# A change to a kernel

A Trainium2 kernel in raw Bass. Each change is traced through the code before it is run; then its result is given, and at the end why.

## The inputs

From the reference program:

~~~python
kernel_name = 'mk_seq_preln_d2_jaxref_r4_7e42b8'
~~~

The reference program's inputs, by name, type and shape:

~~~text
L0_attn_x: float32 [8, 1024, 256]
L0_attn_w_qkv: float32 [256, 768]
L0_attn_w_out: float32 [256, 256]
L0_ffn_proj: float32 [256, 16]
L0_ffn_C1: float32 [16, 128]
L0_ffn_Win1: float32 [257, 128]
L0_ffn_Wout1: float32 [1024, 128]
L0_ffn_C2: float32 [16, 128]
L0_ffn_Win2: float32 [1025, 128]
L0_ffn_Wout2: float32 [256, 128]
L1_attn_Wq_down: float32 [256, 1024]
L1_attn_Wk_down: float32 [256, 1024]
L1_attn_Wv_down: float32 [256, 1024]
L1_attn_Wq_up_c: float32 [64, 8]
L1_attn_Wq_up_e: float32 [64, 8]
L1_attn_Wk_up_c: float32 [64, 8]
L1_attn_Wk_up_e: float32 [64, 8]
L1_attn_Wv_up: float32 [64, 16]
L1_attn_Wc: float32 [256, 256]
L1_ffn_Ws1: float32 [256, 128]
L1_ffn_Ws2: float32 [128, 256]
L1_ffn_W1: float32 [8, 256, 128]
L1_ffn_W2: float32 [8, 128, 256]
L1_ffn_Wr: float32 [256, 8]
~~~

## The kernel

This version passes the check below. Parts that the changes do not touch are left out, as marked.

~~~python
import concourse.bass as bass
from concourse import mybir
from concourse.alu_op_type import AluOpType as ALU
from contextlib import ExitStack
F32 = mybir.dt.float32
BF16 = mybir.dt.bfloat16
ACT = mybir.ActivationFunctionType
AX = mybir.AxisListType
P = 128
BANK = 512
LN_EPS = 1e-5
NEG = -1.0e30
LOWEST = -3.0e38
B, T, D = 8, 1024, 256
H = 16
DH = D // H
TT = T // P
KD = D // P
NC = T // BANK
TPC = TT // NC
L = 64
E0, R, O = 16, 128, 1024
OC = O // P
NE, FE = 8, 128
HG = 4
NG = H // HG
MH = P // DH
SCALE = DH ** -0.5
NP = 3
ROWS_A = DH * 2 * NP
ROWS_S = ROWS_A + DH
ROWS = ROWS_S + NP
STACK_DMAS = 5
NBUF = 3
PBUF = 4
LAG = 2
EARLY_BANKS = (0, 1, 2, 3, 4, 5)
PROJ_BANKS = (0, 1, 2)
FFN_BANKS = (0, 1, 2, 3)
S_BANKS = (3, 4, 5)
O_BANKS = (6, 7)
def score_parts(i):
    return [(p, min(BANK, P * (i + 1) - BANK * p)) for p in range(NC) if P * (i + 1) > BANK * p]
def query_range(j, c):
    return max(P * j, BANK * c), BANK * (c + 1)
def key_tiles(c):
    return range(TPC * (c + 1))
def score_keys(g, c):
    tiles = list(reversed(range(TPC * c, TPC * (c + 1))))
    pairs = [(i, h) for h in range(HG) for i in tiles] if g == c == 0 else [(i, h) for i in tiles for h in range(HG)]
    return [("s", g, c, i, h, p) for i, h in pairs for p, _ in score_parts(i)]
def woven(main, others):
    def work(item):
        kind, *key = item
        if kind == "s":
            g, c, i, h, p = key
            return dict(score_parts(i))[p] + 60
        if kind == "st":
            g, c, j, h = key
            a, z = query_range(j, c)
            return z - a
        if kind == "pv":
            g, c, j = key
            a, z = query_range(j, c)
            return HG * (z - a)
        return {"v": 2000, "qk": 2000}.get(kind, 0)
    whole, part = sum(map(work, main)), sum(map(work, others))
    order, others, passed, given = [], list(others), 0, 0
    for item in main:
        while others and given * whole <= passed * part:
            order.append(others.pop(0))
            given += work(order[-1])
        order.append(item)
        passed += work(item)
    return order + others
def attention_order():
    units = [(g, c) for g in range(NG) for c in range(NC)]
    def scores(*which):
        items, turn = [], []
        for u in which:
            keys = score_keys(*u)
            items += keys[:2] + turn + keys[2:] + [("mx", *u)]
            turn = [("mt", *u)]
        return items, turn
    def steps(which):
        items = []
        for u in which:
            for j in key_tiles(u[1]):
                items += [("st", *u, j, h) for h in range(HG // 2)]
                held.append(("pv", *u, j))
                if len(held) > LAG:
                    items.append(held.pop(0))
                items += [("st", *u, j, h) for h in range(HG // 2, HG)]
                if u != units[0] and j == LAG - 1:
                    items.append(("o", *units[units.index(u) - 1]))
                if u == units[1] and j < 4:
                    items += split(("swap", "add", "rest", "last")[j], 1)
                if u != units[0] and j == TPC - 1:
                    items.append(("nm", *units[units.index(u) - 1]))
        return items
    def split(stage, c):
        return [(stage, 1, c, w) for w in range(2)]
    held = []
    values = [("v", tp) for tp in range(TT // 2)]
    others = [("qk", 1, c, w) for c in range(NC) for w in range(2)]
    first, turn = scores(units[0])
    order = values[:2] + woven(first, values[2:])
    second = score_keys(*units[1])
    order += second[:2] + turn + woven(others, second[2:8]) + split("swap", 0)
    order += woven(steps(units[:1]), second[8:16] + split("add", 0) + second[16:24] + split("rest", 0)
                   + second[24:] + [("mx", *units[1])] + split("last", 0))
    later, turn = scores(*units[2:])
    later = later[:2] + [("mt", *units[1])] + later[2:]
    lead = len(score_keys(*units[2])) + 2
    order += later[:lead]
    among, rest = steps(units[1:-2]), steps(units[-2:-1])
    order += woven(among, later[lead:] + turn) + rest + steps(units[-1:])
    return order + held + [("o", *units[-1]), ("nm", *units[-1])]
def plan_banks():
    place, used, before = {}, [0] * 8, {}
    def put(key, bank):
        place[key] = (bank, used[bank])
        used[bank] += 1
    turn = 0
    def ring(banks, *key):
        nonlocal turn
        put(key, banks[turn % len(banks)])
        turn += 1
    for l in range(2):
        for c in range(NC):
            for kd in range(KD):
                ring(EARLY_BANKS, "xt", 2 * l, c, kd)
            for w in range(2):
                ring(EARLY_BANKS, "qk", l, 0, c, w)
        for kind, *key in ORDER:
            if kind in ("v", "qk"):
                ring(PROJ_BANKS, kind, l, *key)
        before[l] = list(used)
        for c in range(NC):
            for kd in range(KD):
                ring(PROJ_BANKS, "yt", l, c, kd)
        for tp in range(TT // 2):
            ring(PROJ_BANKS, "ao", l, tp)
        for c in range(NC):
            for kd in range(KD):
                ring(FFN_BANKS, "xt", 2 * l + 1, c, kd)
        if l == 0:
# ... lines 148 to 155 left out
            for c in range(NC):
# ... lines 157 to 159 left out
                for tp in range(TPC // 2):
                    ring(FFN_BANKS, "fo", c, tp)
        else:
            ring(FFN_BANKS, "route")
            put(("any",), 4)
            for experts in ([NE], range(NE)):
                units = [(e, c) for e in experts for c in range(NC)]
                for u in range(len(units) + 1):
                    if u < len(units):
                        ring(FFN_BANKS, "he", *units[u])
                    if u:
                        for tp in range(TPC // 2):
                            ring(FFN_BANKS, "eo", *units[u - 1], tp)
    return place, before
ORDER = attention_order()
def plan_scores():
    index, t_index, step_index, diagonal_index, unit_index = {}, {}, {}, {}, {}
    for l in range(2):
        for kind, *key in ORDER:
            if kind in ("s", "mt", "nm"):
                index[(kind, l, *key)] = len(index)
            elif kind == "st":
                g, c, j, h = key
                t_index[l, g, c, j, h] = len(t_index)
                if h == 0:
                    step_index[l, g, c, j] = len(step_index)
                    if j // TPC == c:
                        diagonal_index[l, g, c, j] = len(diagonal_index)
                    if j == 0:
                        unit_index[l, g, c] = len(unit_index)
    return index, t_index, step_index, diagonal_index, unit_index
def transformer_kernel(nc, x_d, w_qkv_d, w_out_d, proj_d, c1_d, win1_d, wout1_d, c2_d, win2_d, wout2_d,
                       wqd_d, wkd_d, wvd_d, wquc_d, wque_d, wkuc_d, wkue_d, wvu_d, wc_d,
                       ws1_d, ws2_d, w1_d, w2_d, wr_d, cos_d, sin_d, kidx_d, out_d):
    place, before_scores = plan_banks()
    sidx, tidx, step_of, diagonal_of, unit_of = plan_scores()
    ctx = ExitStack()
    with ctx:
        def sb(name, shape, dt=F32):
            return ctx.enter_context(nc.sbuf_tensor(name, shape, dt))
# ... lines 200 to 203 left out
        y, yT = xn, xnT
        parts = sb("parts", [P, 2, 2, NP, T], BF16)
        stk = sb("stk", [P, NBUF, 2, HG, T], BF16)
        probs = sb("probs", [P, PBUF, HG, BANK])
        vaug = sb("vaug", [P, TT, H, DH + 1])
        oT = sb("oT", [P, T])
        mx = sb("mx", [P, HG, TT, 2])
# ... lines 211 to 268 left out
        ps = ctx.enter_context(nc.psum_tensor("ps", [P, 8 * BANK], F32))
# ... lines 270 to 273 left out
        def sem(name):
            return ctx.enter_context(nc.semaphore(name))
# ... lines 276 to 286 left out
        ln_var = sem("ln_var")
        ln_rstd = sem("ln_rstd")
        xn_ready = sem("xn_ready")
        part0_ready = sem("part0_ready")
        rest_ready = sem("rest_ready")
        part1_ready = sem("part1_ready")
        parts_ready = sem("parts_ready")
        swap_ready = sem("swap_ready")
        rotated_ready = sem("rotated_ready")
        gmax_ready = sem("gmax_ready")
        flag_ready = sem("flag_ready")
        rope_ready = sem("rope_ready")
        stk_loaded = [[sem(f"stk_loaded{b}_{h}") for h in range(HG)] for b in range(NBUF)]
        m_loaded = sem("m_loaded")
        s_full = sem("s_full")
        s_drained = sem("s_drained")
        mx_ready = sem("mx_ready")
        st_full = sem("st_full")
        exp_done = sem("exp_done")
        p_ready = sem("p_ready")
        pv_done = sem("pv_done")
        o_drained = sem("o_drained")
        ent_var = sem("ent_var")
        ent_rstd = sem("ent_rstd")
        delta_ready = sem("delta_ready")
        sqrt_ready = sem("sqrt_ready")
# ... lines 313 to 319 left out
        act_chain = sem("act_chain")
        last = dve_chain = sem("dve_chain")
        pass_sems = range(first.num, last.num + 1)
        def arrived(eng, *key):
            b, n = place[key]
            eng.wait_ge(full[b], n + 1)
            return bank[b]
        def begin_pass(eng, b):
            eng.wait_ge(next_pass, b + 1)
            eng.sem_inc(begun, 1)
        def buffer_of(e, c):
            return (NC * (0 if e == NE else e + 1) + c) % 4
        def read_out(*key):
            return drained[place[key][0]]
        block = ctx.enter_context(nc.Block())
        @block.sync
        def _(sp):
            loads = [
                (wqkv[0][:], w_qkv_d.rearrange("(k p) n -> p k n", p=P)),
                (wo[0][:], w_out_d.rearrange("(k p) n -> p k n", p=P)),
                (down[:, 0], wqd_d.rearrange("(k p) n -> p k n", p=P)),
                (down[:, 1], wkd_d.rearrange("(k p) n -> p k n", p=P)),
                (down[:, 2], wvd_d.rearrange("(k p) n -> p k n", p=P)),
                (wo1_s, wout1_d.rearrange("(o p) r -> p o r", p=P)),
                (wo2_s, wout2_d.rearrange("(o p) r -> p o r", p=P)),
                (projw[:], proj_d.rearrange("(k p) n -> p k n", p=P)),
                (c12[:, 0], c1_d), (c12[:, 1], c2_d),
                (win1[:], win1_d[0:D, :].rearrange("(k p) r -> p k r", p=P)),
# ... lines 348 to 356 left out
            for e in range(NE):
                loads.append((w1[:, e], w1_d[e].rearrange("(k p) f -> p k f", p=P)))
                loads.append((w2[:, e], w2_d[e]))
            half = DH // 2
            for r in range(2):
                rows = slice(L * r, L * (r + 1))
                loads += [(up[rows, 0, 0:half], wquc_d), (up[rows, 0, half:DH], wque_d),
                          (up[rows, 1, 0:half], wkuc_d), (up[rows, 1, half:DH], wkue_d),
                          (up[rows, 2], wvu_d)]
            sp.dma_start(x_in[:], x_d[0].rearrange("(t p) d -> p t d", p=P)).then_inc(x_loaded, 16)
            for dst, src in loads:
                sp.dma_start(dst, src).then_inc(w_loaded, 16)
            sp.wait_ge(w_loaded, 16 * len(loads))
            sp.sem_inc(w_const, 1)
            sp.sem_inc(stored, 16)
            sp.wait_ge(part_done, 4)
            sp.sem_clear(pass_sems)
            sp.sem_inc(next_pass, 1)
            def load_stack(l, g):
                m, buf = g // 2, g % NBUF
                sp.wait_ge(parts_ready, 8 * l + 4 * (m + 1))
                if NG * l + g >= NBUF:
                    done = NG * l + g - NBUF
                    sp.wait_ge(st_full, tidx[done // NG, done % NG, NC - 1, TT - 1, HG - 1] + 1)
                for h in range(HG):
                    rows = slice(DH * ((g % 2) * HG + h), DH * ((g % 2) * HG + h + 1))
                    ends = parts[rows, m].rearrange("d w p t -> d (w p) t")[:, 0:2 * NP:2 * NP - 1, :]
                    for t in range(2):
                        block = slice(DH * NP * t, DH * NP * (t + 1))
                        k = parts[rows, m, 1, t:t + 1, :].broadcast_to([DH, NP, T])
                        sp.dma_start(stk[block, buf, 0, h, :], parts[rows, m, 0, :, :]).then_inc(stk_loaded[buf][h], 16)
                        sp.dma_start(stk[block, buf, 1, h, :], k).then_inc(stk_loaded[buf][h], 16)
                    sp.dma_start(stk[ROWS_A:ROWS_S, buf, :, h, :], ends).then_inc(stk_loaded[buf][h], 16)
            def load_max(l, g, c):
                sp.wait_ge(s_drained, sidx["mt", l, g, c] + 1)
                sp.dma_start(stk[ROWS_S:ROWS, g % NBUF, 0, :, BANK * c:BANK * (c + 1)], mT[:]).then_inc(m_loaded, 16)
            with sp.Fori(0, B) as b:
                for l in range(2):
                    load_stack(l, 0)
                    load_stack(l, 1)
                    for c in range(NC):
                        load_max(l, 0, c)
                    load_max(l, 1, 0)
                    load_stack(l, 2)
                    load_max(l, 1, 1)
                    load_max(l, 2, 0)
                    load_stack(l, 3)
                    load_max(l, 2, 1)
                    for c in range(NC):
                        load_max(l, 3, c)
                    if l == 0:
                        for tp in range(TT // 2):
                            bk, n = place["ao", 0, tp]
                            sp.wait_ge(drained[bk], n + 1)
                        sp.dma_start(x_in[:], x_d[(b + 1) % B].rearrange("(t p) d -> p t d", p=P)).then_inc(x_loaded, 16)
                sp.wait_ge(x_done, 1)
                sp.dma_start(out_d[b].rearrange("(t p) d -> p t d", p=P), x[:]).then_inc(stored, 16)
                sp.wait_ge(part_done, 4)
                sp.sem_clear(pass_sems)
                sp.sem_inc(next_pass, 1)
            sp.wait_ge(stored, 16 * (B + 1))
            sp.wait_ge(x_loaded, 16 * (B + 1))
        @block.tensor
        def _(pe):
            def claim(*key):
                b, n = place[key]
                if n:
                    pe.wait_ge(drained[b], n)
                return bank[b], full[b]
            def in_sbuf(*key):
                b, n = place[key]
                pe.wait_ge(drained[b], n + 1)
            pe.wait_ge(w_const, 2)
            unit = 0
            def setup_bank():
                nonlocal unit
                if unit >= 4:
                    pe.wait_ge(w_drained, unit - 3)
                unit += 1
                return bank[(unit - 1) % 4]
# ... lines 437 to 464 left out
            def transposed_x(s, c):
                pe.wait_ge(xn_ready, NC * s + c + 1)
                for kd in range(KD):
                    pt, done = claim("xt", s, c, kd)
                    for i in range(TPC):
                        ins = pe.transpose(pt[:, P * i:P * (i + 1)], xn[:, TPC * c + i, P * kd:P * (kd + 1)], ident[:])
                    ins.then_inc(done, 1)
            def need_xT(s, c):
                for kd in range(KD):
                    in_sbuf("xt", s, c, kd)
            def project_qk(l, m, c, w):
                pt, done = claim("qk", l, m, c, w)
                for kd in range(KD):
                    ins = pe.matmul(pt, wqkv[l][:, kd, D * w + P * m:D * w + P * (m + 1)],
                                    xnT[:, kd, BANK * c:BANK * (c + 1)], start=kd == 0, stop=kd == KD - 1)
                ins.then_inc(done, 1)
            def by_token(pt, left, right, tiles, n_k):
                for i, t in enumerate(tiles):
                    for kd in range(n_k):
                        ins = pe.matmul(pt[:, D * i:D * (i + 1)], left(kd, t), right(kd), start=kd == 0, stop=kd == n_k - 1)
                return ins
            def score_unit(l, g, c, i, h, p, width):
                n, buf = sidx["s", l, g, c, i, h, p], g % NBUF
                if n >= len(S_BANKS):
                    pe.wait_ge(s_drained, n - len(S_BANKS) + 1)
                out = s_bank[n % len(S_BANKS)][:, 0:width]
                lhsT = stk[0:ROWS_S, buf, 0, h, P * i:P * (i + 1)]
                diagonal = BANK * p + width == P * (i + 1)
                ins = pe.matmul(out, lhsT, stk[0:ROWS_S, buf, 1, h, BANK * p:BANK * p + width], start=True, stop=not diagonal)
                if diagonal:
                    ins = pe.matmul(out[:, width - P:width], ident_b[:], mask_b[:], start=False, stop=True)
                ins.then_inc(s_full, 1)
            def score(l, g, c, i, h, p):
                if i == TPC - 1:
                    stack_ready(l, g, h)
                score_unit(l, g, c, i, h, p, dict(score_parts(i))[p])
            def stack_ready(l, g, h):
                uses = 1 + (g >= NBUF) + l * (1 + (g % NBUF + NBUF < NG))
                pe.wait_ge(stk_loaded[g % NBUF][h], STACK_DMAS * 16 * uses)
            def max_rows(l, g, c):
                n = sidx["mt", l, g, c]
                pe.wait_ge(s_drained, n - len(S_BANKS) + 1)
                pe.wait_ge(mx_ready, unit_of[l, g, c] + 1)
                rows = s_bank[n % len(S_BANKS)][0:NP * HG, 0:BANK // 2].bitcast(BF16)
                for i in range(TPC):
                    ins = pe.transpose(rows[:, P * i:P * (i + 1)], mparts[:, i].rearrange("q p h -> q (p h)"), ident_b[:])
                ins.then_inc(s_full, 1)
            def normalise(l, g, c):
                n = sidx["nm", l, g, c]
                pe.wait_ge(s_drained, n - len(S_BANKS) + 1)
                pe.wait_ge(o_drained, unit_of[l, g, c] + 1)
                for i in range(TPC):
                    t = TPC * c + i
                    ins = pe.transpose(s_bank[n % len(S_BANKS)][:, P * i:P * (i + 1)], oT[:, P * t:P * (t + 1)], ident[:])
                ins.then_inc(s_full, 1)
            def scores_t(l, g, c, j, h):
                n, buf = tidx[l, g, c, j, h], g % NBUF
                if j == 0 and h == 0:
                    pe.wait_ge(m_loaded, 16 * (unit_of[l, g, c] + 1))
                if n >= len(st_bank):
                    pe.wait_ge(exp_done, n - len(st_bank) + 1)
                a, z = query_range(j, c)
                pe.matmul(st_bank[n % len(st_bank)][:, a - BANK * c:z - BANK * c], stk[0:ROWS, buf, 1, h, P * j:P * (j + 1)],
                          stk[0:ROWS, buf, 0, h, a:z], start=True, stop=True).then_inc(st_full, 1)
            def weigh_values(l, g, c, j):
                if j // TPC == c:
                    pe.wait_ge(p_ready, HG * (diagonal_of[l, g, c, j] + 1))
                else:
                    pe.wait_ge(exp_done, tidx[l, g, c, j, HG - 1] + 1)
                if j == 0 and unit_of[l, g, c] >= NC:
                    pe.wait_ge(o_drained, unit_of[l, g, c] - NC + 1)
                a, z = query_range(j, c)
                for h in range(HG):
                    ins = pe.matmul(o_bank[c][32 * h:32 * h + DH + 1, a - BANK * c:z - BANK * c],
                                    vaug[:, j, HG * g + h, :], probs[:, step_of[l, g, c, j] % PBUF, h, a - BANK * c:z - BANK * c],
                                    start=j == 0, stop=j == TPC * (c + 1) - 1)
                ins.then_inc(pv_done, 1)
            def banks_read(l, banks):
                for b in banks:
                    if before_scores[l][b]:
                        pe.wait_ge(drained[b], before_scores[l][b])
            def attention(l):
                for c in range(NC):
                    transposed_x(2 * l, c)
                    need_xT(2 * l, c)
                    for w in range(2):
                        project_qk(l, 0, c, w)
                first = set()
                for kind, *key in ORDER:
                    if kind not in first:
                        banks_read(l, {"s": S_BANKS + O_BANKS, "st": PROJ_BANKS}.get(kind, ()))
                        first.add(kind)
                    if kind == "qk":
                        project_qk(l, *key)
                    elif kind == "v":
                        tp, = key
                        pt, done = claim("v", l, tp)
                        by_token(pt, lambda kd, t: xnT[:, kd, P * t:P * (t + 1)], lambda kd: wqkv[l][:, kd, 2 * D:3 * D],
                                 (2 * tp, 2 * tp + 1), KD).then_inc(done, 1)
                    elif kind == "s":
                        score(l, *key)
                    elif kind == "mt":
                        max_rows(l, *key)
                    elif kind == "st":
                        scores_t(l, *key)
                    elif kind == "pv":
                        if key[2] == 0 and key[0] == 0:
                            for tp in range(TT // 2):
                                in_sbuf("v", l, tp)
                        weigh_values(l, *key)
                    elif kind == "nm":
                        normalise(l, *key)
                pe.wait_ge(exp_done, tidx[l, NG - 1, NC - 1, TT - 1, HG - 1] + 1)
                pe.wait_ge(s_drained, sidx["nm", l, NG - 1, NC - 1] + 1)
                for c in range(NC):
                    for kd in range(KD):
# ... lines 581 to 616 left out
                def hidden(c, o):
                    pt, done = claim("hid", c, o)
                    pe.matmul(pt, wout1T[:, P * o:P * (o + 1)], z1[c], start=True, stop=True).then_inc(done, 1)
# ... lines 620 to 647 left out
                def up_unit(e, c):
                    pt, done = claim("he", e, c)
                    for kd in range(KD):
                        ins = pe.matmul(pt, w1[:, e, kd, :], xnT[:, kd, BANK * c:BANK * (c + 1)], start=kd == 0, stop=kd == KD - 1)
                    ins.then_inc(done, 1)
                def down_unit(e, c):
                    in_sbuf("he", e, c)
                    for tp in range(TPC // 2):
                        pt, done = claim("eo", e, c, tp)
                        by_token(pt, lambda kd, t: hq[buffer_of(e, c)][:, P * t:P * (t + 1)], lambda kd: w2[:, e, :],
                                 (2 * tp, 2 * tp + 1), 1).then_inc(done, 1)
                def experts(which):
                    units = [(e, c) for e in which for c in range(NC)]
                    for u in range(len(units) + 1):
                        if u < len(units):
                            up_unit(*units[u])
                        if u:
                            down_unit(*units[u - 1])
# ... lines 666 to 681 left out
        def _(act):
            unit = 0
            def setup_copy(dst, n=BANK):
                nonlocal unit
                act.wait_ge(w_full, unit + 1)
                src = bank[unit % 4][:, 0:n]
                if len(dst.shape) == 3:
                    src = src.rearrange("p (a n) -> p a n", a=dst.shape[1])
                act.activation(dst, src, ACT.Copy).then_inc(w_drained, 1)
                unit += 1
# ... lines 692 to 705 left out
            def copy_xT(name, s, c, kd):
                pt = arrived(act, name, s, c, kd)
                act.activation(xnT[:, kd, BANK * c:BANK * (c + 1)], pt, ACT.Copy).then_inc(read_out(name, s, c, kd), 1)
            def copy_q(l, m, c, w):
                u = 4 * m + 2 * c + w
                pt = arrived(act, "qk", l, m, c, w)
                act.activation(qf[u], pt, ACT.Copy).then_inc(read_out("qk", l, m, c, w), 1)
            def part0(l, m, c, w):
                u = 4 * m + 2 * c + w
                bk, k = place["qk", l, m, c, w]
                if l == 0 and m == 0:
                    src = arrived(act, "qk", l, m, c, w)
                elif l == 0:
                    src = qf[u]
                    act.wait_ge(drained[bk], k + 1)
                else:
                    src = qs[u]
                    act.wait_ge(rope_ready, u + 1)
                act.activation(parts[:, m, w, 0, BANK * c:BANK * (c + 1)], src, ACT.Copy).then_inc(part0_ready, 1)
            def part1(l, m, c, w):
                u = 4 * m + 2 * c + w
                act.wait_ge(rest_ready, 8 * l + u + 1)
                act.activation(parts[:, m, w, 1, BANK * c:BANK * (c + 1)], qf[u], ACT.Copy).then_inc(part1_ready, 1)
            def copy_v(l, tp):
                pt = arrived(act, "v", l, tp)
                act.activation(vaug[:, 2 * tp:2 * tp + 2, :, 0:DH], pt.rearrange("p (t h d) -> p t h d", t=2, h=H),
                               ACT.Copy).then_inc(read_out("v", l, tp), 1)
            def weights(l, g, c, j, h):
                step, n = step_of[l, g, c, j], tidx[l, g, c, j, h]
                if h == 0 and step >= PBUF:
                    act.wait_ge(pv_done, step - PBUF + 1)
                a, z = query_range(j, c)
                act.wait_ge(st_full, n + 1)
                act.activation(probs[:, step % PBUF, h, a - BANK * c:z - BANK * c], st_bank[n % len(st_bank)][:, a - BANK * c:z - BANK * c],
                               ACT.Exp, scale=SCALE).then_inc(exp_done, 1)
            def copy_o(l, g, c):
                u = unit_of[l, g, c]
                act.wait_ge(pv_done, step_of[l, g, c, TPC * (c + 1) - 1] + 1)
                if u >= NC:
                    key = ("nm", l, g - 1, c) if g else ("nm", l - 1, NG - 1, c)
                    act.wait_ge(s_drained, sidx[key] + 1)
                act.activation(oT[:, BANK * c:BANK * (c + 1)], o_bank[c], ACT.Copy).then_inc(o_drained, 1)
            def attention(l):
                for c in range(NC):
                    for kd in range(KD):
                        copy_xT("xt", 2 * l, c, kd)
                    for step in ([copy_q] if l else []) + [part0, part1]:
                        for w in range(2):
                            step(l, 0, c, w)
                for kind, *key in ORDER:
                    if kind == "v":
                        copy_v(l, *key)
                    elif kind == "qk":
                        copy_q(l, *key)
                    elif kind == "add":
                        part0(l, *key)
                    elif kind == "rest":
                        part1(l, *key)
                    elif kind == "st":
                        weights(l, *key)
                    elif kind == "o":
                        copy_o(l, *key)
                for c in range(NC):
# ... lines 769 to 799 left out
                def experts(which):
                    for e in which:
                        for c in range(NC):
                            u = NC * (0 if e == NE else e + 1) + c
                            pt = arrived(act, "he", e, c)
                            if u >= 4:
                                act.wait_ge(hq_ready, u - 3)
                            act.activation(hr[buffer_of(e, c)], pt, ACT.Relu).then_inc(relu_ready, 1)
# ... lines 808 to 820 left out
        def _(pool):
            n = 0
            def done(ins):
                nonlocal n
                n += 1
                ins.then_inc(act_chain, 1)
                pool.wait_ge(act_chain, n)
            done(pool.memset(ident[:], 0.0))
            done(pool.memset(ident_b[:], 0.0))
            done(pool.memset(mask_b[:], 0.0))
            done(pool.memset(neg_half[:], -0.5))
            for t in (ident, ident_b):
                done(pool.affine_select(out=t[:], in_=t[:], compare_op=ALU.not_equal, fill=1.0, base=0,
                                        pattern=[[-1, P]], channel_multiplier=1))
            pool.affine_select(out=mask_b[:], in_=mask_b[:], compare_op=ALU.is_ge, fill=NEG, base=0,
                               pattern=[[-1, P]], channel_multiplier=1).then_inc(w_const, 1)
            pool.drain().then_inc(part_done, 1)
            def inverse_root(s):
                for c in range(NC):
                    pool.wait_ge(ln_var, NC * s + c + 1)
                    tiles = slice(TPC * c, TPC * (c + 1))
                    pool.tensor_tensor(rstd[:, tiles], veps[:, tiles], neg_half[:, tiles], ALU.pow).then_inc(ln_rstd, 1)
            def rotated(m, c, w):
                u = 4 * m + 2 * c + w
                bk, k = place["qk", 1, m, c, w]
                pool.wait_ge(drained[bk], k + 1)
                if u >= 6:
                    pool.wait_ge(rope_ready, u - 1)
                cols = slice(BANK * c, BANK * (c + 1))
                pool.tensor_tensor(qc[u], qf[u], cos[:, cols], ALU.mult).then_inc(rotated_ready, 1)
                pool.wait_ge(swap_ready, u + 1)
                pool.tensor_tensor(qs[u], qs[u], sin[:, cols], ALU.mult).then_inc(rotated_ready, 1)
            def attention(l):
                inverse_root(2 * l)
                if l:
                    for c in range(NC):
                        for w in range(2):
                            rotated(0, c, w)
                for kind, *key in ORDER:
                    if kind == "swap" and l:
                        rotated(*key)
                    if kind != "st" or key[2] // TPC != key[1]:
                        continue
                    g, c, j, h = key
                    pool.wait_ge(exp_done, tidx[l, g, c, j, h] + 1)
                    diag = probs[:, step_of[l, g, c, j] % PBUF, h, P * j - BANK * c:P * (j + 1) - BANK * c]
                    pool.affine_select(out=diag, in_=diag, compare_op=ALU.is_ge, fill=0.0, base=0,
                                       pattern=[[1, P]], channel_multiplier=-1).then_inc(p_ready, 1)
            with pool.Fori(0, B) as b:
                begin_pass(pool, b)
                attention(0)
                inverse_root(1)
                pool.wait_ge(ent_var, 1)
                pool.tensor_tensor(zsm[:, 2, :], zsm[:, 1, :], neg_half[:], ALU.pow).then_inc(ent_rstd, 1)
                attention(1)
                inverse_root(3)
                pool.drain().then_inc(part_done, 1)
        @block.vector
        def _(dve):
            links = 0
            def link(ins):
                nonlocal links
                links += 1
                ins.then_inc(dve_chain, 1)
                dve.wait_ge(dve_chain, links)
            dve.memset(vaug[:], 1.0)
            dve.memset(mx[:], LOWEST)
            dve.wait_ge(w_drained, 21)
            for buf in range(NBUF):
# ... lines 890 to 893 left out
            def row_statistics(s, c, src):
                tiles = range(TPC * c, TPC * (c + 1))
                for t in tiles:
                    ins = dve.bn_stats(st6[:, t, :], src[:, t, :])
                link(ins)
                for t in tiles:
                    ins = dve.bn_aggr(mv[:, t, :], st6[:, t, :])
                link(ins)
                cs = slice(TPC * c, TPC * (c + 1))
                dve.tensor_scalar(veps[:, cs], mv[:, cs, 1], LN_EPS, None, ALU.add).then_inc(ln_var, 1)
            def normalised(s, c, src):
                dve.wait_ge(ln_rstd, NC * s + c + 1)
                for t in range(TPC * c, TPC * (c + 1)):
                    ins = dve.tensor_scalar(xn[:, t, :], src[:, t, :], mv[:, t, 0:1], rstd[:, t:t + 1],
                                            ALU.subtract, ALU.mult)
                ins.then_inc(xn_ready, 1)
            def swap_pairs(l, m, c, w):
                if l == 0:
                    return
                u = 4 * m + 2 * c + w
                bk, k = place["qk", l, m, c, w]
                dve.wait_ge(drained[bk], k + 1)
                if u >= 6:
                    dve.wait_ge(rest_ready, 8 + u - 1)
                dve.stream_shuffle(qs[u], qf[u], [i ^ 1 for i in range(32)]).then_inc(swap_ready, 1)
            def rotate(l, m, c, w):
                if l == 0:
                    return
                u = 4 * m + 2 * c + w
                dve.wait_ge(rotated_ready, 2 * u + 2)
                dve.tensor_tensor(qs[u], qs[u], qc[u], ALU.add).then_inc(rope_ready, 1)
            def rest(l, m, c, w):
                u = 4 * m + 2 * c + w
                bk, k = place["qk", l, m, c, w]
                src = qs[u] if l else qf[u]
                dve.wait_ge(part0_ready, 8 * l + u + 1)
                if l == 0 and m == 0:
                    src = arrived(dve, "qk", l, m, c, w)
                dve.tensor_tensor(qf[u], src, parts[:, m, w, 0, BANK * c:BANK * (c + 1)], ALU.subtract).then_inc(rest_ready, 1)
                if l == 0 and m == 0:
                    dve.wait_ge(rest_ready, u + 1)
                    dve.sem_inc(drained[bk], 1)
            def part2(l, m, c, w):
                u = 4 * m + 2 * c + w
                dve.wait_ge(part1_ready, 8 * l + u + 1)
                cols = slice(BANK * c, BANK * (c + 1))
                dve.tensor_tensor(parts[:, m, w, 2, cols], qf[u], parts[:, m, w, 1, cols], ALU.subtract).then_inc(parts_ready, 1)
            def maximum(l, g, c, i, h, p, width):
                n = sidx["s", l, g, c, i, h, p]
                dve.wait_ge(s_full, n + 1)
                dve.tensor_reduce(mx[:, h, i, p:p + 1], s_bank[n % len(S_BANKS)][:, 0:width], AX.X, ALU.max).then_inc(s_drained, 1)
            def split_max(l, g, c):
                dve.wait_ge(s_drained, sidx["s", l, *score_keys(g, c)[-1][1:]] + 1)
                tiles = mx[:, :, TPC * c:TPC * (c + 1), :]
                link(dve.tensor_reduce(negm[:].rearrange("q i h -> q h i"), tiles, AX.X, ALU.max, negate=True))
                link(dve.tensor_copy(mparts[:, :, 0], negm[:]))
                link(dve.tensor_tensor(negr[:], negm[:], mparts[:, :, 0], ALU.subtract))
                link(dve.tensor_copy(mparts[:, :, 1], negr[:]))
                dve.tensor_tensor(mparts[:, :, 2], negr[:], mparts[:, :, 1], ALU.subtract).then_inc(mx_ready, 1)
            def max_rows(l, g, c):
                n = sidx["mt", l, g, c]
                dve.wait_ge(s_full, n + 1)
                if unit_of[l, g, c]:
                    dve.wait_ge(m_loaded, 16 * unit_of[l, g, c])
                rows = s_bank[n % len(S_BANKS)][0:NP * HG, 0:BANK // 2].bitcast(BF16)
                dve.tensor_copy(mT[:], rows).then_inc(s_drained, 1)
            def normalise(l, g, c):
                n = sidx["nm", l, g, c]
                dve.wait_ge(s_full, n + 1)
                dve.wait_ge(s_drained, n)
                src = s_bank[n % len(S_BANKS)].rearrange("q (t h v) -> q t h v", t=TPC, h=HG)
                link(dve.reciprocal(rec[:], src[:, :, :, DH]))
                dst = y[:, TPC * c:TPC * (c + 1), HG * DH * g:HG * DH * (g + 1)].rearrange("q t (h d) -> q t h d", h=HG)
                w = rec[:].rearrange("q t (h a) -> q t h a", a=1).broadcast_to([P, TPC, HG, DH])
                dve.tensor_tensor(dst, src[:, :, :, 0:DH], w, ALU.mult).then_inc(s_drained, 1)
            def add_to_x(tiles, pt, base, key):
                dve.tensor_tensor(x[:, tiles, :], pt.rearrange("p (t d) -> p t d", t=2), base[:, tiles, :], ALU.add)\
                    .then_inc(read_out(*key), 1)
            def settled(*keys):
                for key in keys:
                    bk, k = place[key]
                    dve.wait_ge(drained[bk], k + 1)
            def attention(l, src, pass_index):
                if l == 0:
                    for c in range(NC):
                        row_statistics(0, c, src)
                for c in range(NC):
                    normalised(2 * l, c, src)
                for c in range(NC):
                    for step in (swap_pairs, rotate, rest, part2):
                        for w in range(2):
                            step(l, 0, c, w)
                for kind, *key in ORDER:
                    if kind == "mx":
                        split_max(l, *key)
                    elif kind == "mt":
                        max_rows(l, *key)
                    elif kind == "nm":
                        normalise(l, *key)
                    elif kind == "s":
                        maximum(l, *key, dict(score_parts(key[2]))[key[4]])
                    elif kind == "swap":
                        swap_pairs(l, *key)
                    elif kind == "add":
                        rotate(l, *key)
                    elif kind == "rest":
                        rest(l, *key)
                    elif kind == "last":
                        part2(l, *key)
                if l == 0:
                    dve.wait_ge(stored, 16 * pass_index + 16)
                for c in range(NC):
                    pairs = range(TPC // 2 * c, TPC // 2 * (c + 1))
                    for tp in pairs:
                        pt = arrived(dve, "ao", l, tp)
                        add_to_x(slice(2 * tp, 2 * tp + 2), pt, src, ("ao", l, tp))
                    settled(*[("ao", l, tp) for tp in pairs])
                    row_statistics(2 * l + 1, c, x)
                for c in range(NC):
                    normalised(2 * l + 1, c, x)
            def entmax():
                def wide(v):
                    return v.rearrange("p (t a) -> p t a", a=1).broadcast_to([P, TT, E0])
                def every(v):
                    return v.rearrange("p (a k) -> p a k", a=1).broadcast_to([P, TT, E0])
# ... lines 1019 to 1053 left out
                link(dve.tensor_tensor(zt[:], zt[:], every(kidx[:, 1, :]), ALU.add))
                dve.tensor_scalar(zt[:], zt[:], 1e-34, None, ALU.max).then_inc(delta_ready, 1)
                dve.wait_ge(sqrt_ready, 1)
                tau = cum[:, 2, 0:TT, :]
# ... lines 1058 to 1066 left out
            def gated(pt, bias, key, c, n, dst, src_key):
                settled((key, c))
                dve.scalar_tensor_tensor(dst, pt, bias[:, 0:1], gsb[2 * c + n], ALU.add, ALU.mult).then_inc(read_out(*src_key), 1)
            def first_ffn():
                entmax()
# ... lines 1072 to 1082 left out
            def second_ffn():
# ... lines 1084 to 1098 left out
                def square(e, c):
                    u = NC * (0 if e == NE else e + 1) + c
                    dve.wait_ge(relu_ready, u + 1)
                    pt = arrived(dve, "he", e, c)
                    dve.scalar_tensor_tensor(hq[buffer_of(e, c)], pt, 0.0, hr[buffer_of(e, c)], ALU.max, ALU.mult)\
                        .then_inc(hq_ready, 1)
                    dve.wait_ge(hq_ready, u + 1)
                    dve.sem_inc(read_out("he", e, c), 1)
                def experts(which):
                    units = [(e, c) for e in which for c in range(NC)]
                    for u in range(len(units) + 1):
# ... lines 1110 to 1114 left out
                        for tp in range(TPC // 2):
# ... lines 1116 to 1123 left out
                            dve.scalar_tensor_tensor(x[:, t + 1, :], pt[:, D:2 * D], gate[:, t + 1, e:e + 1], x[:, t + 1, :],
                                                     ALU.mult, ALU.add).then_inc(read_out(*key), 1)
                pt = arrived(dve, "any")
                link(dve.tensor_reduce(flag[:], pt[0:1, 0:P], AX.X, ALU.max))
# ... lines 1128 to 1143 left out
_INS = ['L0_attn_x', 'L0_attn_w_qkv', 'L0_attn_w_out', 'L0_ffn_proj', 'L0_ffn_C1', 'L0_ffn_Win1', 'L0_ffn_Wout1',
# ... lines 1145 to 1147 left out
def rope_tables():
    import numpy as np
    half = DH // 2
    inv = (1.0 / np.float32(10000.0) ** (np.arange(0, half, 2, dtype=np.float32) / np.float32(half))).astype(np.float32)
    freqs = np.arange(T, dtype=np.float32)[:, None] * inv[None, :]
    emb = np.concatenate((freqs, freqs), axis=-1).T
    cos = np.ones((DH, T), np.float32)
    sin = np.zeros((DH, T), np.float32)
    cos[half:] = np.cos(emb)
    sin[half:] = np.sin(emb)
    sin[half::2] *= -1.0
    return np.tile(cos, (MH, 1)), np.tile(sin, (MH, 1))
def kernel(**inputs):
# ... lines 1161 to 1170 left out
    args = [nc.dram_tensor(name, a.shape, mybir.dt.from_np(a.dtype), kind="ExternalInput").ap() for name, a in arrays.items()]
    out = nc.dram_tensor("out", (B, T, D), F32, kind="ExternalOutput").ap()
# ... lines 1173 to 1176 left out
~~~

## The check

Each version is built for the chip and then run in the instruction-level simulator with its race detector on. The run must end, and the outputs must be finite and agree with the reference within bounds. A version can fail by a data race, a semaphore race, a deadlock, NaN or inf, wrong values, a read of memory that it has not written, or a refusal by the build. The simulator fills memory that was never written with NaN and refuses most reads of bytes that still belong to an earlier tile.

## Change 1, to the kernel above

~~~diff
--- before.py
+++ after.py
@@ -33,6 +33,7 @@
 STACK_DMAS = 5
 NBUF = 3
 PBUF = 4
+TURN = 4
 LAG = 2
 EARLY_BANKS = (0, 1, 2, 3, 4, 5)
 PROJ_BANKS = (0, 1, 2)
@@ -73,13 +74,13 @@
         order.append(item)
         passed += work(item)
     return order + others
-def attention_order():
+def attention_order(l):
     units = [(g, c) for g in range(NG) for c in range(NC)]
     def scores(*which):
         items, turn = [], []
         for u in which:
             keys = score_keys(*u)
-            items += keys[:2] + turn + keys[2:] + [("mx", *u)]
+            items += keys[:TURN] + turn + keys[TURN:] + [("mx", *u)]
             turn = [("mt", *u)]
         return items, turn
     def steps(which):
@@ -93,24 +94,25 @@
                 items += [("st", *u, j, h) for h in range(HG // 2, HG)]
                 if u != units[0] and j == LAG - 1:
                     items.append(("o", *units[units.index(u) - 1]))
-                if u == units[1] and j < 4:
-                    items += split(("swap", "add", "rest", "last")[j], 1)
+                if u == units[1] and j < len(late):
+                    items += split(late[j], 1)
                 if u != units[0] and j == TPC - 1:
                     items.append(("nm", *units[units.index(u) - 1]))
         return items
     def split(stage, c):
         return [(stage, 1, c, w) for w in range(2)]
     held = []
+    late = ("swap", "add", "rest", "last") if l else ("rest", "last")
     values = [("v", tp) for tp in range(TT // 2)]
     others = [("qk", 1, c, w) for c in range(NC) for w in range(2)]
     first, turn = scores(units[0])
     order = values[:2] + woven(first, values[2:])
     second = score_keys(*units[1])
-    order += second[:2] + turn + woven(others, second[2:8]) + split("swap", 0)
+    order += second[:TURN] + turn + woven(others, second[TURN:8]) + split("swap", 0)
     order += woven(steps(units[:1]), second[8:16] + split("add", 0) + second[16:24] + split("rest", 0)
-                   + second[24:] + [("mx", *units[1])] + split("last", 0))
+                   + second[24:] + [("mx", *units[1])] + split("last", 0) + ([] if l else split("add", 1)))
     later, turn = scores(*units[2:])
-    later = later[:2] + [("mt", *units[1])] + later[2:]
+    later = later[:TURN] + [("mt", *units[1])] + later[TURN:]
     lead = len(score_keys(*units[2])) + 2
     order += later[:lead]
     among, rest = steps(units[1:-2]), steps(units[-2:-1])
@@ -132,7 +134,7 @@
                 ring(EARLY_BANKS, "xt", 2 * l, c, kd)
             for w in range(2):
                 ring(EARLY_BANKS, "qk", l, 0, c, w)
-        for kind, *key in ORDER:
+        for kind, *key in ORDER[l]:
             if kind in ("v", "qk"):
                 ring(PROJ_BANKS, kind, l, *key)
         before[l] = list(used)
@@ -171,11 +173,11 @@
                         for tp in range(TPC // 2):
                             ring(FFN_BANKS, "eo", *units[u - 1], tp)
     return place, before
-ORDER = attention_order()
+ORDER = [attention_order(l) for l in range(2)]
 def plan_scores():
     index, t_index, step_index, diagonal_index, unit_index = {}, {}, {}, {}, {}
     for l in range(2):
-        for kind, *key in ORDER:
+        for kind, *key in ORDER[l]:
             if kind in ("s", "mt", "nm"):
                 index[(kind, l, *key)] = len(index)
             elif kind == "st":
@@ -297,6 +299,7 @@
         flag_ready = sem("flag_ready")
         rope_ready = sem("rope_ready")
         stk_loaded = [[sem(f"stk_loaded{b}_{h}") for h in range(HG)] for b in range(NBUF)]
+        first_loaded = [sem(f"first_loaded{h}") for h in range(HG)]
         m_loaded = sem("m_loaded")
         s_full = sem("s_full")
         s_drained = sem("s_drained")
@@ -332,6 +335,17 @@
         def read_out(*key):
             return drained[place[key][0]]
         block = ctx.enter_context(nc.Block())
+        def load_head(eng, l, g, h):
+            m, buf = g // 2, g % NBUF
+            loaded = stk_loaded[buf][h] if g else first_loaded[h]
+            rows = slice(DH * ((g % 2) * HG + h), DH * ((g % 2) * HG + h + 1))
+            ends = parts[rows, m].rearrange("d w p t -> d (w p) t")[:, 0:2 * NP:2 * NP - 1, :]
+            for t in range(2):
+                block = slice(DH * NP * t, DH * NP * (t + 1))
+                k = parts[rows, m, 1, t:t + 1, :].broadcast_to([DH, NP, T])
+                eng.dma_start(stk[block, buf, 0, h, :], parts[rows, m, 0, :, :]).then_inc(loaded, 16)
+                eng.dma_start(stk[block, buf, 1, h, :], k).then_inc(loaded, 16)
+            eng.dma_start(stk[ROWS_A:ROWS_S, buf, :, h, :], ends).then_inc(loaded, 16)
         @block.sync
         def _(sp):
             loads = [
@@ -373,20 +387,13 @@
             sp.sem_clear(pass_sems)
             sp.sem_inc(next_pass, 1)
             def load_stack(l, g):
-                m, buf = g // 2, g % NBUF
+                m = g // 2
                 sp.wait_ge(parts_ready, 8 * l + 4 * (m + 1))
                 if NG * l + g >= NBUF:
                     done = NG * l + g - NBUF
                     sp.wait_ge(st_full, tidx[done // NG, done % NG, NC - 1, TT - 1, HG - 1] + 1)
-                for h in range(HG):
-                    rows = slice(DH * ((g % 2) * HG + h), DH * ((g % 2) * HG + h + 1))
-                    ends = parts[rows, m].rearrange("d w p t -> d (w p) t")[:, 0:2 * NP:2 * NP - 1, :]
-                    for t in range(2):
-                        block = slice(DH * NP * t, DH * NP * (t + 1))
-                        k = parts[rows, m, 1, t:t + 1, :].broadcast_to([DH, NP, T])
-                        sp.dma_start(stk[block, buf, 0, h, :], parts[rows, m, 0, :, :]).then_inc(stk_loaded[buf][h], 16)
-                        sp.dma_start(stk[block, buf, 1, h, :], k).then_inc(stk_loaded[buf][h], 16)
-                    sp.dma_start(stk[ROWS_A:ROWS_S, buf, :, h, :], ends).then_inc(stk_loaded[buf][h], 16)
+                for h in range(HG // 2 if g == 0 else HG):
+                    load_head(sp, l, g, h)
             def load_max(l, g, c):
                 sp.wait_ge(s_drained, sidx["mt", l, g, c] + 1)
                 sp.dma_start(stk[ROWS_S:ROWS, g % NBUF, 0, :, BANK * c:BANK * (c + 1)], mT[:]).then_inc(m_loaded, 16)
@@ -499,8 +506,8 @@
                     stack_ready(l, g, h)
                 score_unit(l, g, c, i, h, p, dict(score_parts(i))[p])
             def stack_ready(l, g, h):
-                uses = 1 + (g >= NBUF) + l * (1 + (g % NBUF + NBUF < NG))
-                pe.wait_ge(stk_loaded[g % NBUF][h], STACK_DMAS * 16 * uses)
+                loaded = stk_loaded[g % NBUF][h] if g else first_loaded[h]
+                pe.wait_ge(loaded, STACK_DMAS * 16 * (l + 1))
             def max_rows(l, g, c):
                 n = sidx["mt", l, g, c]
                 pe.wait_ge(s_drained, n - len(S_BANKS) + 1)
@@ -550,7 +557,7 @@
                     for w in range(2):
                         project_qk(l, 0, c, w)
                 first = set()
-                for kind, *key in ORDER:
+                for kind, *key in ORDER[l]:
                     if kind not in first:
                         banks_read(l, {"s": S_BANKS + O_BANKS, "st": PROJ_BANKS}.get(kind, ()))
                         first.add(kind)
@@ -752,7 +759,7 @@
                     for step in ([copy_q] if l else []) + [part0, part1]:
                         for w in range(2):
                             step(l, 0, c, w)
-                for kind, *key in ORDER:
+                for kind, *key in ORDER[l]:
                     if kind == "v":
                         copy_v(l, *key)
                     elif kind == "qk":
@@ -856,7 +863,12 @@
                     for c in range(NC):
                         for w in range(2):
                             rotated(0, c, w)
-                for kind, *key in ORDER:
+                pool.wait_ge(parts_ready, 8 * l + 4)
+                if l:
+                    pool.wait_ge(st_full, tidx[0, NG - 1, NC - 1, TT - 1, HG - 1] + 1)
+                for h in range(HG // 2, HG):
+                    load_head(pool, l, 0, h)
+                for kind, *key in ORDER[l]:
                     if kind == "swap" and l:
                         rotated(*key)
                     if kind != "st" or key[2] // TPC != key[1]:
@@ -983,7 +995,7 @@
                     for step in (swap_pairs, rotate, rest, part2):
                         for w in range(2):
                             step(l, 0, c, w)
-                for kind, *key in ORDER:
+                for kind, *key in ORDER[l]:
                     if kind == "mx":
                         split_max(l, *key)
                     elif kind == "mt":
~~~

### Trace

1. Hunks in order.
- `TURN = 4`: new constant.
- `attention_order(l)`: `mt` items move from key 2 to key 4; `late` drops `swap` and `add` of c=1 for l=0, and `split("add", 1)` moves after `split("last", 0)`; `lead` is unchanged. Touches `sidx`, `s_bank`, `part0_ready`, `rest_ready`, `parts_ready`.
- `ORDER[l]` in `plan_banks`, `plan_scores` and the four engine loops.
- New semaphores `first_loaded[0..3]`.
- `load_head`: the five stack DMAs, incrementing `first_loaded[h]` for g=0 and `stk_loaded[buf][h]` otherwise.
- `load_stack`: SP loads only heads 0 and 1 for g=0.
- `stack_ready`: waits `80 * (l + 1)`.
- Pool `attention`: loads heads 2 and 3 of group 0 into `stk` buffer 0.

2. Semaphore counts. g=1 uses `stk_loaded[1]`, g=2 `stk_loaded[2]`, g=3 `stk_loaded[0]`, g=0 `first_loaded`. Each gets one load per layer, 5 × 16 = 80: 80 at l=0, 160 at l=1, which equals the wait. `first_loaded[0..1]` is fed by SP only and `first_loaded[2..3]` by Pool only. The declaration stands between `stk_loaded` and `m_loaded`, before `dve_chain`. `first` is defined in a left-out line. If it did not precede `stk_loaded`, the old counts could not have restarted each pass, so the new semaphores fall inside `pass_sems`.

3. Could a layer-1 load fill the layer-0 count? Pool's l=1 load waits on `st_full` past the last score of layer 0, which follows PE's `stack_ready(0, 0, h)`. SP's wait has `done = 4 + 0 - 3 = 1`, the last `st` of (0, g=1), also later than that PE wait. The counts cannot mix.

4. Overwriting buffer 0 at l=1, g=0. The previous user is (0, g=3). Pool waits for exactly its last `st`. SP waits only for g=1, but also for `parts_ready >= 12`. That needs `part2(1, 0, ·)`, which follows the layer-1 projections on PE, issued after all layer-0 scores; the Trainium skill (PSUM — Partial Sum Buffer) states that matmuls start and complete in program order. At l=0 the Pool load follows `begin_pass`, behind `part_done` of all four engines.

5. Pool's sources. Rows 32..63 of `parts[:, 0]` need all three parts. `parts_ready >= 8l + 4` is the fourth `part2` of m=0, and each `part2` waits on `part1_ready`, behind `rest_ready` and `part0_ready`. The later overwrite of `parts[:, 0]` in layer 1 follows PE work that waited on `first_loaded[2..3]`. Rows `0:ROWS_S` are disjoint from `load_max` rows `ROWS_S:ROWS`, and each head has its own slice.

6. Legality. Source and destination are both bf16, so there is no cast. The broadcast is on the source side, and the Trainium skill (DMA: Bandwidth & Descriptors) allows a source to repeat. Each DMA has 48 or 32 runs of 2 KiB, a small descriptor count. How the builder treats a 16-partition source going to 48 partitions on the Pool queue, the Trainium skill does not say.

7. Does Pool's new wait close a cycle? `parts_ready >= 4` needs `normalised` (from `inverse_root(0)`, issued before). At l=1 it needs `rotated(0, ·)`, also issued before. Later Pool work (`rotated` of m=1, diagonal masks) comes after and is not needed for m=0 parts. The Pool neighbours write `qs`, `qc` and `probs`, not `stk` or `parts`. The DMAs complete before the pass clear, because PE waits for the full 160.

8. `mt` at key 4, unit (0,0). Sixteen keys take n=0..15. Unit (0,1) has two parts per tile, n=16..19 first, then `mt` at n=20. PE waits `s_drained >= 18` and `mx_ready >= 1`. In DVE order `mx` (0,0) precedes n=16, so both arrive. SP's `load_max(l,0,0)` waits `s_drained >= 21`, and the first `st` waits on it afterwards. `mx` overwrites: the keys of (g+1, 0) write tiles 0..3, whose `split_max` ran earlier on DVE through `link`.

9. `mparts` reuse. `split_max` of unit u+1 comes after `mt` of unit u in DVE order. DVE's `max_rows` waits `s_full >= n + 1`, so the PE transposes have finished reading. With 16 or 32 keys per unit, position 4 is still before the next `mx`. For `mT`, `max_rows` waits `m_loaded >= 16·unit` before rewriting.

10. `lead`. `later` = 4 keys, `mt`(0,1), 12 keys, `mx`(1,0): 18 items, and `lead = 16 + 2 = 18`. The cut is the same, and `mt`(0,1) still precedes `steps(units[1:])`.

11. Layer-0 parts order. ACT runs `add`(c=0) twice (counts 5, 6), `rest`(c=0), `add`(c=1) twice (7, 8), then `rest`(c=1) at j=0 of unit (0,1). The counts match `8l + u + 1` for u=4..7. `part0` waits `drained[bk] >= k + 1` from `copy_q`, issued earlier among `others`. DVE `rest` u=6, 7 waits `part0_ready` 7, 8, already issued, and `last` follows at j=1. `swap` and `rotate` do nothing at l=0. How `qf[u]` aliases is in left-out lines. The moved `part0` reads `qf[6..7]` after its writer `copy_q` and before `rest` rewrites it, through `part0_ready`. The first DMAs that read `parts[:, 1]` are those of `load_stack(l, 2)`, under `parts_ready >= 8l + 8`.

12. The weave of `later[18:]` with the steps of units (0,1), (1,0), (1,1), (2,0), (2,1).
- Main work is 15360 `st` plus 13056 `pv` for (0,1), then about 10240, 30720, 10240 and 30720 less held items, roughly 108,000.
- Others sum to 14208 + 6080 + 14208 + 6080 + 14208 = 54784, a ratio of about 0.507.
- Each `mt` shifts by only two keys. `mt`(1,0) comes after about 2,100 given, long before `st`(1,0) at main 28,400.
- `mt`(1,1) comes at given 16,500, main about 32,500, before `st`(1,1) at 38,700. `mt`(2,0) at main about 44,000 and `mt`(2,1) at about 72,500 precede their steps at 69,000 and 79,600.
- The first g=2 key comes at main 28,000, after `last`(1) of both layers.
- The first g=3 key comes at given 34,496, main about 68,000, after the last `st`(0,1) that `load_stack(l, 3)` needs.

13. SP order against PE.
- `load_stack(2)` follows `load_max(1,0)`, whose `mt` precedes the g=2 keys.
- `load_stack(3)` follows `load_max(2,0)`, whose `mt` lies four keys into (2,1), before g=3.
- `load_max(1,1)` needs `mt` four keys into (2,0), which needs stack 2, issued just before it.
- `load_max(2,1)` needs four keys of (3,0), after stack 3.

No cycle forms. `stack_ready` fires at i=3 for every head of the c=0 unit, before its first read.

14. Bank ring. `s_bank[n % 3]` follows `sidx`, rebuilt from `ORDER[l]` for PE and DVE alike. The first `st` still follows all `qk` items, so `banks_read(l, PROJ_BANKS)` covers them.

15. Weighing. No count, order or overwrite traced above fails. The riskiest new access is Pool's write into `stk` buffer 0 at l=1, closed by `pool.wait_ge(st_full, tidx[0, NG - 1, NC - 1, TT - 1, HG - 1] + 1)`, with its read of `parts` closed by `pool.wait_ge(parts_ready, 8 * l + 4)`. The remaining risk is a builder rule on Pool-queue DMAs or their semaphores inside the loop. The version is expected to pass.

Verdict before the run: it passes the check (chance of passing: 77 in 100).

### Result

The version failed with a semaphore race.

~~~text
SemaphoreRace: Pool (I-5567) drains, which waits for semaphore $151 first_loaded2 to reach 320, the software DGE's count for the DMAs it queued on it, but the semaphore is at 160 after being decremented or cleared without a dma_reset: on hardware Pool is still waiting (dma_reset the semaphore before clearing it).
~~~

## Trying a fix

The message names Pool's drain I-5567, which waits for `first_loaded2` (semaphore $151) at 320 and finds 160. For head 2, `load_head(pool, l, 0, h)` queues five DMAs of 16 per layer, 80, so 160 per pass. SP's `sem_clear(pass_sems)` returns the semaphore to zero between passes, but the software DGE's count runs on: after the second pass it is 320 against 160. The change set this off by issuing these loads from Pool on cleared semaphores; `first_loaded[3]` has the same slip. The repair can reset that count or take these DMAs off the software DGE. ACT's queue is hardware DGE, as is SP's, whose `stk_loaded` are cleared likewise. Moving heads 2 and 3 there keeps the split over two issuing engines and PE's constant waits. Uncleared semaphores would need pass-dependent waits in PE's left-out loop.

~~~diff
--- before.py
+++ after.py
@@ -760,4 +760,9 @@
                         for w in range(2):
                             step(l, 0, c, w)
+                act.wait_ge(parts_ready, 8 * l + 4)
+                if l:
+                    act.wait_ge(st_full, tidx[0, NG - 1, NC - 1, TT - 1, HG - 1] + 1)
+                for h in range(HG // 2, HG):
+                    load_head(act, l, 0, h)
                 for kind, *key in ORDER[l]:
                     if kind == "v":
@@ -864,9 +869,4 @@
                         for w in range(2):
                             rotated(0, c, w)
-                pool.wait_ge(parts_ready, 8 * l + 4)
-                if l:
-                    pool.wait_ge(st_full, tidx[0, NG - 1, NC - 1, TT - 1, HG - 1] + 1)
-                for h in range(HG // 2, HG):
-                    load_head(pool, l, 0, h)
                 for kind, *key in ORDER[l]:
                     if kind == "swap" and l:
~~~

Pool queues no DMA in the loop, so its drain has no software count to meet. The new risk is ACT's stall on `parts_ready`: its `part0` and `part1` for both column halves precede it, and DVE's `part2` needs none of ACT's later work, so no cycle forms. `st_full` still orders layer 1's loads after layer 0's stack reads and PE's first waits. PE's wait for 160 precedes the clear. A race hidden by the first failure remains possible. Chance of passing: 88 in 100.

The patched version passed the check.

The run confirms that moving heads 2 and 3 off Pool clears the reported race and brings no new failure; the patched version was not run on a chip. The patch cures the fault: no cleared semaphore now carries a DMA queued by Pool. It gives up Pool as issuer, and ACT now holds its later work until `parts_ready`. Another place is before `sp.sem_clear(pass_sems)`, with the `dma_reset` that the message names; no run tested it.

## Why change 1 failed

The deciding rule comes from the message: Pool's drain waits for the software DGE's own count, and a clear without `dma_reset` does not lower that count.

The drain and the clear also stand in the original kernel. There Pool queued no DMA, so its drain had no such count to wait for.

The message says that Pool would still be waiting on hardware. As `part_done` would stay short of 4, SP would never start the next pass. That is not run on a chip.

The trace in hindsight. Step 7 closed too early: "The DMAs complete before the pass clear, because PE waits for the full 160." That holds, but completion alone does not reset what the issuing engine tracks. Step 2 placed `first_loaded` inside `pass_sems` and counted one pass only.

No step visited `pool.drain().then_inc(part_done, 1)`, which in the failing version follows Pool's first DMAs inside `pool.Fori(0, B)`. The drain, `sp.sem_clear(pass_sems)` and the new Pool loads were all printed. Step 15 named "Pool-queue DMAs or their semaphores inside the loop" as a remaining risk, left it open, and still forecast a pass.

Step 12 miscounted, without bearing on the fault:
- A c=1 unit has 4 × 3328 = 13312 of `st` work, not 15360, and as much `pv`, where the trace has 13056 for (0,1); together that is 26624, not 30720.
- Its score keys weigh 15232, not 14208.
- The totals are 100352 and 57856, a ratio near 0.577.

To carry over. When a change moves DMAs onto the Pool queue inside a loop, check whether their completion semaphore is cleared between passes without a `dma_reset` and whether Pool drains afterwards. Follow the semaphore value and the cumulative queued count through the second pass, not only the first.
